# A change to a kernel

A Trainium2 kernel in Tile for eight cores. Each change is traced through the code before it is run; then its result is given, and at the end why.

## The inputs

From the reference program:

~~~python
kernel_name = 'mk_adj_resnorm_d2_adj_r2_83e2f4'
~~~

The reference program's inputs, by name, type and shape, before any split over the cores:

~~~text
x: bfloat16 [16, 512, 384]
adj: bfloat16 [16, 512, 512]
L0_gnn_wq: bfloat16 [384, 384]
L0_gnn_bq: bfloat16 [384]
L0_gnn_wk: bfloat16 [384, 384]
L0_gnn_bk: bfloat16 [384]
L0_gnn_wv: bfloat16 [384, 384]
L0_gnn_bv: bfloat16 [384]
L0_gnn_wo: bfloat16 [384, 384]
L0_gnn_bo: bfloat16 [384]
L0_gnn_w1: bfloat16 [384, 1536]
L0_gnn_b1: bfloat16 [1536]
L0_gnn_w2: bfloat16 [1536, 384]
L0_gnn_b2: bfloat16 [384]
L0_gnn_alpha1: bfloat16 [384]
L0_gnn_gamma1: bfloat16 [384]
L0_gnn_alpha2: bfloat16 [384]
L0_gnn_gamma2: bfloat16 [384]
L1_gnn_Wq: bfloat16 [384, 384]
L1_gnn_Wk: bfloat16 [384, 384]
L1_gnn_Wv: bfloat16 [384, 384]
L1_gnn_bv: bfloat16 [384]
L1_gnn_Wo: bfloat16 [384, 384]
L1_gnn_bo: bfloat16 [384]
~~~

## The kernel

This version passes the check below.

~~~python
import concourse.bass as bass
from concourse import mybir
from concourse.libnrt import PhysicalAddress
from concourse.masks import make_identity
from concourse.replica_groups import get_dma_mask_from_physical, logical_to_physical_core_id
BF = mybir.dt.bfloat16
F32 = mybir.dt.float32
ACT = mybir.ActivationFunctionType
ALU = mybir.AluOpType
PSUM = bass.MemoryType.PSUM
D = 384
N = 512
F = 1536
NB = 2
def input_shard_spec():
    cores = ("core_a", "core_b", "hbm")
    return {"x": (cores, None, None), "adj": (cores, None, None)}
def bcast_row(vec, p=128):
    return vec[:].unsqueeze(0).to_broadcast([p, vec.shape[0]])
class Kernel:
    def __init__(self, tc, ins, outs):
        self.tc, self.nc, self.ins, self.out = tc, tc.nc, ins, outs[0]
    def setup(self, stack):
        tc, nc, ins = self.tc, self.nc, self.ins
        cp = stack.enter_context(tc.tile_pool(name="const", bufs=1))
        self.cp = cp
        self.wk = stack.enter_context(tc.tile_pool(name="work", bufs=2))
        self.ps = stack.enter_context(tc.tile_pool(name="psum", bufs=1, space=PSUM))
        def t(name, shape, dt=BF, tag=None):
            return cp.tile(shape, dt, name=name, tag=tag or name)
        S = nc.sync
        T = S.dma_start_transpose
        self.t = t
        self.xT = [t(f"xT{b}", [128, 3, N], tag=f"xT{b}") for b in range(NB)]
        self.adjT = [t(f"adjT{b}", [128, 4, N]) for b in range(NB)]
        self.xin = [t(f"xin{b}", [128, 4, D], tag=f"x1{b}") for b in range(NB)]
        self.xbo = [t(f"xbo{b}", [128, 4, D], tag=f"xbo{b}") for b in range(NB)]
        self.xg2 = [t(f"xg2{b}", [128, 4, D]) for b in range(NB)]
        def wload(dst, nm, eng=S):
            eng.dma_start(out=dst[:, :, :], in_=ins[nm][:, :].rearrange("(c p) n -> p c n", p=128))
        def col(name, nm, k, eng=S):
            tl = t(name, [128, k])
            eng.dma_start(out=tl[:], in_=ins[nm][:].rearrange("(c p) -> p c", p=128))
            return tl
        def row(name, nm, eng=S):
            tl = t(name, [128, D])
            eng.dma_start(out=tl[:], in_=bcast_row(ins[nm]))
            return tl
        T(out=self.xT[0][:], in_=ins["x"][0])
        raw = {}
        self.wq, self.wk0 = t("wq", [128, 3, 8, 64]), t("wk0", [128, 3, 8, 64])
        for nm, dst in (("L0_gnn_wq", self.wq), ("L0_gnn_wk", self.wk0)):
            raw[nm] = self.wk.tile([128, 3, D], BF, name="wraw", tag="hs", bufs=1) if nm == "L0_gnn_wq" else self.wk.tile(
                [128, 3, D], BF, name="wraw2", tag="xh", bufs=1
            )
            wload(raw[nm], nm, nc.scalar)
            nc.vector.memset(dst[:, :, :, 48:64], 0.0)
            nc.vector.tensor_copy(dst[:, :, :, 0:48], raw[nm][:].rearrange("p c (h e) -> p c h e", h=8))
        self.bq, self.bk = t("bq", [128, 4]), t("bk", [128, 4])
        for dst, nm in ((self.bq, "L0_gnn_bq"), (self.bk, "L0_gnn_bk")):
            nc.vector.memset(dst[:], 0.0)
            v = ins[nm][:].rearrange("(c j e) -> j e c", j=2, e=48)
            for j in range(2):
                nc.gpsimd.dma_start(out=dst[64 * j : 64 * j + 48, :], in_=v[j])
        self.wv, self.wo = t("wv", [128, 3, D]), t("wo", [128, 3, D])
        wload(self.wv, "L0_gnn_wv", nc.scalar)
        T(out=self.adjT[0][:], in_=ins["adj"][0])
        T(out=self.xT[1][:], in_=ins["x"][1])
        T(out=self.adjT[1][:], in_=ins["adj"][1])
        self.l1 = {}
        def l1w(k):
            self.l1[k] = t("L1" + k, [128, 3, D])
            T(out=self.l1[k][:], in_=ins["L1_gnn_" + k][:, :])
        for k in ("Wq", "Wk", "Wv", "Wo"):
            l1w(k)
        for b in range(NB):
            S.dma_start(out=self.xin[b][:], in_=ins["x"][b].rearrange("(t p) d -> p t d", p=128))
        wload(self.wo, "L0_gnn_wo")
        self.bv0 = col("bv0", "L0_gnn_bv", 3)
        self.bo0 = row("bo0", "L0_gnn_bo")
        w12 = t("w12", [128, 12 * N * 2])
        self.w1 = w12[:, 0 : 3 * F].rearrange("p (c f) -> p c f", c=3)
        self.w2 = w12[:, 3 * F : 6 * F].rearrange("p (c f) -> p c f", c=12)
        self.a1c = col("a1c", "L0_gnn_alpha1", 3)
        self.g1c = col("g1c", "L0_gnn_gamma1", 3)
        wload(self.w1, "L0_gnn_w1")
        self.b1 = col("b1", "L0_gnn_b1", 12)
        self.a1r = row("a1r", "L0_gnn_alpha1")
        self.g1r = row("g1r", "L0_gnn_gamma1")
        self.b2r = row("b2r", "L0_gnn_b2")
        wload(self.w2, "L0_gnn_w2")
        self.a2r = row("a2r", "L0_gnn_alpha2")
        self.g2r = row("g2r", "L0_gnn_gamma2")
        self.bv1 = col("bv1", "L1_gnn_bv", 3)
        self.bo1 = row("bo1", "L1_gnn_bo")
        self.ident = t("ident", [128, 128])
        make_identity(nc, self.ident[:])
        self.b1h = t("b1h", [128, 12], F32)
        self.g1b2 = t("g1b2", [128, D])
        self.qT, self.kT, self.v, self.EB = {}, {}, {}, {}
        for b in range(NB):
            self.qT[0, b] = t(f"q0{b}", [128, 4, N], tag=f"q{b}")
            self.kT[0, b] = t(f"k0{b}", [128, 4, N], tag=f"k{b}")
            self.v[0, b] = t(f"v0{b}", [128, 4, 8, 49], tag=f"v{b}")
            nc.gpsimd.memset(self.v[0, b][:, :, :, 48:49], 1.0)
        self.rc = t("rc", [128, NB, 20, 4], F32)
        self.cx, self.x1T, self.x1bo, self.mine = {}, {}, {}, {}
        self.mhalf = t("mhalf", [128, 1], F32)
        nc.gpsimd.memset(self.mhalf[:], -0.5)
    def residuals(self, b):
        nc = self.nc
        if b == 0:
            nc.gpsimd.tensor_scalar(self.b1h[:], self.b1[:], 0.5, None, ALU.mult)
            nc.gpsimd.tensor_tensor(self.g1b2[:], self.g1r[:], self.b2r[:], ALU.add)
        for q in range(4):
            nc.gpsimd.tensor_tensor(self.xbo[b][:, q, :], self.xin[b][:, q, :], self.bo0[:], ALU.add)
            yield
        for q in range(4):
            nc.gpsimd.tensor_tensor(self.xg2[b][:, q, :], self.xin[b][:, q, :], self.g2r[:], ALU.add)
            yield
    def lin(self, shape, dt=F32):
        return self.ps.tile(shape, dt, name="lin", tag="lin", bufs=3)
    def eb(self, l, b):
        nc = self.nc
        self.EB[l, b] = self.t(f"eb{l}{b}", [128, 4, N], tag=f"eb{b}")
        for kt in range(0, 4, 2):
            nc.scalar.activation(
                self.EB[l, b][:, kt : kt + 2, :], self.adjT[b][:, kt : kt + 2, :], ACT.Exp, scale=float(l + 1)
            )
    def qkv0(self, b):
        nc = self.nc
        for c in range(4):
            if c == 1:
                yield from self.vproj(0, b, self.xT[b], self.wv)
            for w, bias, dst in ((self.wq, self.bq, self.qT[0, b]), (self.wk0, self.bk, self.kT[0, b])):
                p = self.lin([128, N])
                for k in range(3):
                    nc.tensor.matmul(p[:], lhsT=w[:, k, 2 * c : 2 * c + 2, :], rhs=self.xT[b][:, k, :], start=k == 0, stop=k == 2)
                nc.vector.tensor_scalar(dst[:, c, :], p[:], bias[:, c : c + 1], None, ALU.add)
                yield
    def vproj(self, l, b, xT, w):
        nc = self.nc
        H, dh = (8, 48) if l == 0 else (12, 32)
        for q in range(4):
            p = self.lin([128, D])
            for k in range(3):
                nc.tensor.matmul(p[:], lhsT=xT[:, k, q * 128 : (q + 1) * 128], rhs=w[:, k, :], start=k == 0, stop=k == 2)
            nc.vector.tensor_copy(self.v[l, b][:, q, :, 0:dh], p[:].rearrange("p (h e) -> p h e", h=H))
            yield
    def qkv1(self, b):
        nc, t = self.nc, self.t
        self.qT[1, b] = t(f"q1{b}", [128, 3, N], tag=f"q{b}")
        self.kT[1, b] = t(f"k1{b}", [128, 3, N], tag=f"k{b}")
        self.v[1, b] = t(f"v1{b}", [128, 4, 12, 33], tag=f"v{b}")
        nc.gpsimd.memset(self.v[1, b][:, :, :, 32:33], 1.0)
        for c in range(3):
            if c == 1:
                yield from self.vproj(1, b, self.x1T[b], self.l1["Wv"])
            for w, dst in ((self.l1["Wq"], self.qT[1, b]), (self.l1["Wk"], self.kT[1, b])):
                p = self.lin([128, N])
                for k in range(3):
                    nc.tensor.matmul(p[:], lhsT=w[:, k, c * 128 : (c + 1) * 128], rhs=self.x1T[b][:, k, :], start=k == 0, stop=k == 2)
                nc.vector.tensor_copy(dst[:, c, :], p[:])
                yield
    def attn(self, l, b):
        nc = self.nc
        H, dh, scale = (8, 48, 48.0**-0.5) if l == 0 else (12, 32, 384.0**-0.5)
        e = dh + 1
        self.cx[l, b] = self.t(f"cx{l}{b}", [128, 4, D], tag=f"cx{b}")
        qT, kT, V, EB, cx = self.qT[l, b], self.kT[l, b], self.v[l, b], self.EB[l, b], self.cx[l, b]
        pend = []
        nstep = 0
        for pr in range(H // 2):
            ctx = self.ps.tile([128, 2, 4, e], F32, name="ctx", tag="ctx", bufs=1)
            if l == 0:
                ch, p0s = pr, (0, 64)
            else:
                ch, p0s = pr // 2, (64 * (pr % 2), 64 * (pr % 2) + 32)
            for kt in range(4):
                sc = self.ps.tile([128, 2, N], F32, name="sc", tag="sc", bufs=2)
                for j, p0 in enumerate(p0s):
                    nc.tensor.matmul(
                        sc[:, j, :], lhsT=kT[p0 : p0 + dh, ch, kt * 128 : (kt + 1) * 128], rhs=qT[p0 : p0 + dh, ch, :], start=True, stop=True
                    )
                pt = self.wk.tile([128, 2, N], BF, name="pt", tag="pt", bufs=5)
                nc.scalar.activation(pt[:], sc[:], ACT.Exp, scale=scale)
                eng = nc.gpsimd if nstep % 5 == 2 else nc.vector
                nstep += 1
                eng.tensor_tensor(pt[:], pt[:], EB[:, kt, :].unsqueeze(1).to_broadcast([128, 2, N]), ALU.mult)
                def av(pt=pt, ctx=ctx, pr=pr, kt=kt):
                    for j in range(2):
                        for q in range(4):
                            nc.tensor.matmul(
                                ctx[:, j, q, :],
                                lhsT=pt[:, j, q * 128 : (q + 1) * 128],
                                rhs=V[:, kt, 2 * pr + j, :],
                                start=(kt == 0 and j == 0 and q == 0),
                                stop=kt == 3,
                                skip_group_check=True,
                            )
                    if kt == 3:
                        h0 = (0 if l == 0 else 8) + 2 * pr
                        rc = self.rc[:, b, h0 : h0 + 2, :]
                        nc.vector.reciprocal(rc, ctx[:, :, :, dh])
                        for j in range(2):
                            h = 2 * pr + j
                            nc.vector.tensor_tensor(
                                cx[:, :, h * dh : (h + 1) * dh],
                                ctx[:, j, :, 0:dh],
                                self.rc[:, b, h0 + j, :].unsqueeze(2).to_broadcast([128, 4, dh]),
                                ALU.mult,
                            )
                pend.append(av)
                if len(pend) > 2:
                    pend.pop(0)()
                yield
        for f in pend:
            f()
            yield
    def transp(self, src, dst, scalars):
        nc = self.nc
        for c in range(3):
            p = self.lin([128, N], BF)
            for q in range(4):
                nc.tensor.transpose(p[:, q * 128 : (q + 1) * 128], src[:, q, c * 128 : (c + 1) * 128], self.ident[:])
            scalars(dst[:, c, :], p[:], c)
            yield
    def post0(self, b):
        nc = self.nc
        cT = self.wk.tile([128, 3, N], BF, name="cT", tag="cT", bufs=1)
        yield from self.transp(
            self.cx[0, b], cT, lambda o, i, c: nc.vector.tensor_scalar(o, i, self.bv0[:, c : c + 1], None, ALU.add)
        )
        xn = self.wk.tile([128, 4, D], BF, name="xn", tag="xn", bufs=1)
        res = self.wk.tile([128, 4, D], BF, name="res", tag="res", bufs=1)
        for q in range(4):
            p = self.lin([128, D])
            for k in range(3):
                nc.tensor.matmul(p[:], lhsT=cT[:, k, q * 128 : (q + 1) * 128], rhs=self.wo[:, k, :], start=k == 0, stop=k == 2)
            r = self.wk.tile([128, D], F32, name="r1", tag="r1", bufs=3)
            nc.vector.tensor_tensor(r[:], p[:], self.xbo[b][:, q, :], ALU.add)
            self.rms(r, xn[:, q, :])
            nc.gpsimd.tensor_tensor(res[:, q, :], xn[:, q, :], self.a1r[:], ALU.mult)
            nc.gpsimd.tensor_tensor(res[:, q, :], res[:, q, :], self.g1b2[:], ALU.add)
            yield
        xh = self.wk.tile([128, 3, N], BF, name="xh", tag="xh", bufs=1)
        yield from self.transp(
            xn,
            xh,
            lambda o, i, c: nc.vector.tensor_scalar(o, i, self.a1c[:, c : c + 1], self.g1c[:, c : c + 1], ALU.mult, ALU.add),
        )
        hs = self.wk.tile([128, 12, N], BF, name="hs", tag="hs", bufs=1)
        for f in range(12):
            p = self.lin([128, N])
            for k in range(3):
                nc.tensor.matmul(p[:], lhsT=self.w1[:, k, f * 128 : (f + 1) * 128], rhs=xh[:, k, :], start=k == 0, stop=k == 2)
            u = self.wk.tile([128, N], F32, name="u", tag="u", bufs=2)
            nc.scalar.activation(u[:], p[:], ACT.Tanh, bias=self.b1h[:, f : f + 1], scale=0.5)
            u1 = self.wk.tile([128, N], BF, name="u1", tag="u1", bufs=3)
            nc.gpsimd.tensor_scalar(u1[:], u[:], 1.0, None, ALU.add)
            nc.vector.scalar_tensor_tensor(hs[:, f, :], p[:], self.b1[:, f : f + 1], u1[:], ALU.add, ALU.mult)
            yield
        x1 = self.t(f"x1{b}", [128, 4, D], tag=f"x1{b}")
        self.x1bo[b] = self.t(f"x1bo{b}", [128, 4, D], tag=f"xbo{b}")
        self.x1T[b] = self.t(f"x1T{b}", [128, 3, N], tag=f"xT{b}")
        for q in range(4):
            p = self.lin([128, D])
            for f in range(12):
                nc.tensor.matmul(p[:], lhsT=hs[:, f, q * 128 : (q + 1) * 128], rhs=self.w2[:, f, :], start=f == 0, stop=f == 11)
                if f == 5:
                    yield
            r = self.wk.tile([128, D], F32, name="r1", tag="r1", bufs=3)
            nc.vector.scalar_tensor_tensor(r[:], p[:], 0.5, res[:, q, :], ALU.mult, ALU.add)
            y = self.wk.tile([128, D], F32, name="y", tag="y", bufs=2)
            rs = self.rstd(r)
            nc.vector.scalar_tensor_tensor(y[:], r[:], rs[:], self.a2r[:], ALU.mult, ALU.mult)
            z = self.wk.tile([128, D], F32, name="z", tag="z", bufs=2)
            nc.vector.tensor_tensor(z[:], y[:], self.xg2[b][:, q, :], ALU.add)
            self.ln(z, x1[:, q, :])
            nc.gpsimd.tensor_tensor(self.x1bo[b][:, q, :], x1[:, q, :], self.bo1[:], ALU.add)
            yield
        yield from self.transp(x1, self.x1T[b], lambda o, i, c: nc.vector.tensor_copy(o, i))
    def rstd(self, r):
        nc = self.nc
        j = self.wk.tile([128, D], BF, name="sqj", tag="sqj", bufs=2)
        ms = self.wk.tile([128, 1], F32, name="ms", tag="ms", bufs=8)
        nc.scalar.activation(j[:], r[:], ACT.Square, scale=float(D) ** -0.5, accum_out=ms[:])
        rs = self.wk.tile([128, 1], F32, name="rs", tag="rs", bufs=8)
        self.rsqrt(rs, ms[:], 1e-6)
        return rs
    def rsqrt(self, rs, var, eps):
        nc = self.nc
        nc.gpsimd.tensor_scalar(rs[:], var, eps, None, ALU.add)
        nc.gpsimd.tensor_tensor(rs[:], rs[:], self.mhalf[:], ALU.pow)
    def rms(self, r, out):
        rs = self.rstd(r)
        self.nc.vector.tensor_scalar(out, r[:], rs[:], None, ALU.mult)
    def ln(self, z, out):
        nc = self.nc
        st = self.wk.tile([128, 6], F32, name="st", tag="st", bufs=4)
        nc.vector.bn_stats(st[:], z[:])
        mv = self.wk.tile([128, 2], F32, name="mv", tag="mv", bufs=4)
        nc.vector.bn_aggr(mv[:], st[:])
        rs = self.wk.tile([128, 1], F32, name="rs", tag="rs", bufs=8)
        self.rsqrt(rs, mv[:, 1:2], 1e-5)
        nc.vector.tensor_scalar(out, z[:], mv[:, 0:1], rs[:], ALU.subtract, ALU.mult)
    def post1(self, b):
        nc = self.nc
        self.mine[b] = mine = self.t(f"mine{b}", [128, 4, D], tag=f"xT{b}")
        cT = self.wk.tile([128, 3, N], BF, name="cT", tag="cT", bufs=1)
        yield from self.transp(
            self.cx[1, b], cT, lambda o, i, c: nc.vector.tensor_scalar(o, i, self.bv1[:, c : c + 1], None, ALU.add)
        )
        for q in range(4):
            p = self.lin([128, D])
            for k in range(3):
                nc.tensor.matmul(p[:], lhsT=cT[:, k, q * 128 : (q + 1) * 128], rhs=self.l1["Wo"][:, k, :], start=k == 0, stop=k == 2)
            z = self.wk.tile([128, D], F32, name="z", tag="z", bufs=2)
            nc.vector.tensor_tensor(z[:], p[:], self.x1bo[b][:, q, :], ALU.add)
            self.ln(z, mine[:, q, :])
            yield
    def gather(self):
        tc, nc = self.tc, self.nc
        E = mybir.EngineType
        every = [self.t(f"every{b}", [128, 8, 4 * D], tag=("every0", "w12")[b]) for b in range(NB)]
        src = [self.mine[b][:].rearrange("p t d -> p (t d)") for b in range(NB)]
        ov = self.out.rearrange("(r b) (t p) d -> b r p t d", b=NB, p=128)
        with tc.collective(replica_groups=[list(range(8))], shared_outs=[e[:] for e in every], sems=NB) as cc:
            for arm in tc.SwitchCoreId([E.Pool, E.SP], n=128):
                rank = arm.logical % 8
                base = arm.logical - rank
                root = phys(base)
                if not rank:
                    cc.wait_entry_barrier(synchronizes=[e[:] for e in every])
                for b in range(NB):
                    if rank:
                        cc.remote_dma(
                            every[b][:, rank, :],
                            src[b],
                            remote_sem=cc.sems[b],
                            pid=root.pnc,
                            routing_id=root.rid,
                            dma_engine_mask=get_dma_mask_from_physical(arm.pa.phys, root.phys),
                        )
                    else:
                        inc = sum(get_dma_mask_from_physical(phys(base + r).phys, root.phys).bit_count() for r in range(1, 8))
                        nc.sync.dma_start(out=ov[b, 0], in_=self.mine[b][:])
                        cc.wait_inc(cc.sems[b], inc, acquire=[every[b][:]])
                        for r in range(1, 8):
                            nc.sync.dma_start(out=ov[b, r], in_=every[b][:, r, :].rearrange("p (t d) -> p t d", t=4))
def phys(logical):
    return PhysicalAddress.from_phys(logical_to_physical_core_id(logical, 0))
def drain(g):
    for _ in g:
        pass
def merge(a, na, b, nb):
    a, b = iter(a), iter(b)
    alive = [True, True]
    while any(alive):
        for i, (g, n) in enumerate(((a, na), (b, nb))):
            for _ in range(n):
                if alive[i]:
                    try:
                        next(g)
                    except StopIteration:
                        alive[i] = False
def chain(*gs):
    for g in gs:
        yield from g
def kernel(tc, ins, outs):
    from contextlib import ExitStack
    with ExitStack() as stack:
        K = Kernel(tc, ins, outs)
        K.setup(stack)
        g = K.qkv0(0)
        for _ in range(6):
            next(g)
        K.eb(0, 0)
        merge(K.attn(0, 0), 4, chain(g, K.qkv0(1)), 5)
        drain(K.residuals(0))
        K.eb(0, 1)
        merge(K.attn(0, 1), 2, chain(K.post0(0), K.qkv1(0)), 5)
        drain(K.residuals(1))
        K.eb(1, 0)
        merge(K.attn(1, 0), 2, chain(K.post0(1), K.qkv1(1)), 4)
        K.eb(1, 1)
        merge(K.attn(1, 1), 3, K.post1(0), 1)
        drain(K.post1(1))
        K.gather()
~~~

## The check

Each version is built for the chip and then run in the instruction-level simulator with its race detector on. The run must end, and the outputs must be finite and agree with the reference within bounds. A version can fail by a data race, a semaphore race, a deadlock, NaN or inf, wrong values, a read of memory that it has not written, or a refusal by the build. The simulator fills memory that was never written with NaN and refuses most reads of bytes that still belong to an earlier tile. Tile gives a tile its slot at its first write; tiles of one tag take their slots in the order in which the code first writes them, while other ready work may be reordered; a deadlock over slots is found when the kernel is built.

## Change 1, to the kernel above

~~~diff
--- before.py
+++ after.py
@@ -12,6 +12,7 @@
 N = 512
 F = 1536
 NB = 2
+HORDER = {2: (0, 1), 4: (0, 2, 1, 3)}
 def input_shard_spec():
     cores = ("core_a", "core_b", "hbm")
     return {"x": (cores, None, None), "adj": (cores, None, None)}
@@ -105,12 +106,16 @@
             nc.gpsimd.memset(self.v[0, b][:, :, :, 48:49], 1.0)
         self.rc = t("rc", [128, NB, 20, 4], F32)
         self.cx, self.x1T, self.x1bo, self.mine = {}, {}, {}, {}
-        self.mhalf = t("mhalf", [128, 1], F32)
+        self.mhalf = t("mhalf", [128, 4], F32)
         nc.gpsimd.memset(self.mhalf[:], -0.5)
+        self.eps5 = t("eps5", [128, 1], F32)
+        nc.gpsimd.memset(self.eps5[:], 1e-5)
+        self.b1f = t("b1f", [128, 12], F32)
     def residuals(self, b):
         nc = self.nc
         if b == 0:
             nc.gpsimd.tensor_scalar(self.b1h[:], self.b1[:], 0.5, None, ALU.mult)
+            nc.gpsimd.tensor_copy(self.b1f[:], self.b1[:])
             nc.gpsimd.tensor_tensor(self.g1b2[:], self.g1r[:], self.b2r[:], ALU.add)
         for q in range(4):
             nc.gpsimd.tensor_tensor(self.xbo[b][:, q, :], self.xin[b][:, q, :], self.bo0[:], ALU.add)
@@ -137,7 +142,7 @@
                 for k in range(3):
                     nc.tensor.matmul(p[:], lhsT=w[:, k, 2 * c : 2 * c + 2, :], rhs=self.xT[b][:, k, :], start=k == 0, stop=k == 2)
                 nc.vector.tensor_scalar(dst[:, c, :], p[:], bias[:, c : c + 1], None, ALU.add)
-                yield
+                yield 1
     def vproj(self, l, b, xT, w):
         nc = self.nc
         H, dh = (8, 48) if l == 0 else (12, 32)
@@ -146,7 +151,7 @@
             for k in range(3):
                 nc.tensor.matmul(p[:], lhsT=xT[:, k, q * 128 : (q + 1) * 128], rhs=w[:, k, :], start=k == 0, stop=k == 2)
             nc.vector.tensor_copy(self.v[l, b][:, q, :, 0:dh], p[:].rearrange("p (h e) -> p h e", h=H))
-            yield
+            yield 1
     def qkv1(self, b):
         nc, t = self.nc, self.t
         self.qT[1, b] = t(f"q1{b}", [128, 3, N], tag=f"q{b}")
@@ -161,94 +166,112 @@
                 for k in range(3):
                     nc.tensor.matmul(p[:], lhsT=w[:, k, c * 128 : (c + 1) * 128], rhs=self.x1T[b][:, k, :], start=k == 0, stop=k == 2)
                 nc.vector.tensor_copy(dst[:, c, :], p[:])
-                yield
+                yield 1
     def attn(self, l, b):
         nc = self.nc
         H, dh, scale = (8, 48, 48.0**-0.5) if l == 0 else (12, 32, 384.0**-0.5)
         e = dh + 1
         self.cx[l, b] = self.t(f"cx{l}{b}", [128, 4, D], tag=f"cx{b}")
         qT, kT, V, EB, cx = self.qT[l, b], self.kT[l, b], self.v[l, b], self.EB[l, b], self.cx[l, b]
-        pend = []
-        nstep = 0
-        for pr in range(H // 2):
-            ctx = self.ps.tile([128, 2, 4, e], F32, name="ctx", tag="ctx", bufs=1)
-            if l == 0:
-                ch, p0s = pr, (0, 64)
-            else:
-                ch, p0s = pr // 2, (64 * (pr % 2), 64 * (pr % 2) + 32)
+        if l == 0:
+            groups = [(c, 0) for c in range(4)]
+            hn, qn, step = 2, 4, 64
+        else:
+            groups = [(c, 2 * h) for c in range(3) for h in range(2)] if b == 0 else [(c, 2 * h) for h in range(2) for c in range(3)]
+            hn, qn, step = 4, 2, 32
+        for c, q0 in groups:
+            ctx = self.ps.tile([128, hn, qn, e], F32, name="ctx", tag="ctx", bufs=1)
+            qs = slice(q0 * 128, (q0 + qn) * 128)
             for kt in range(4):
-                sc = self.ps.tile([128, 2, N], F32, name="sc", tag="sc", bufs=2)
-                for j, p0 in enumerate(p0s):
+                sc = self.ps.tile([128, hn, qn * 128], F32, name="sc", tag="sc", bufs=2)
+                for j in HORDER[hn]:
+                    p0 = j * step
                     nc.tensor.matmul(
-                        sc[:, j, :], lhsT=kT[p0 : p0 + dh, ch, kt * 128 : (kt + 1) * 128], rhs=qT[p0 : p0 + dh, ch, :], start=True, stop=True
+                        sc[:, j, :], lhsT=kT[p0 : p0 + dh, c, kt * 128 : (kt + 1) * 128], rhs=qT[p0 : p0 + dh, c, qs], start=True, stop=True
                     )
-                pt = self.wk.tile([128, 2, N], BF, name="pt", tag="pt", bufs=5)
+                pt = self.wk.tile([128, hn, qn * 128], BF, name="pt", tag="pt", bufs=5)
                 nc.scalar.activation(pt[:], sc[:], ACT.Exp, scale=scale)
-                eng = nc.gpsimd if nstep % 5 == 2 else nc.vector
-                nstep += 1
-                eng.tensor_tensor(pt[:], pt[:], EB[:, kt, :].unsqueeze(1).to_broadcast([128, 2, N]), ALU.mult)
-                def av(pt=pt, ctx=ctx, pr=pr, kt=kt):
-                    for j in range(2):
-                        for q in range(4):
+                eng = nc.gpsimd if self.pos % 5 == 2 and self.pos < 66 else nc.vector
+                eng.tensor_tensor(pt[:], pt[:], EB[:, kt, qs].unsqueeze(1).to_broadcast([128, hn, qn * 128]), ALU.mult)
+                def av(pt=pt, ctx=ctx, c=c, q0=q0, kt=kt):
+                    for j in range(hn):
+                        for q in range(qn):
                             nc.tensor.matmul(
                                 ctx[:, j, q, :],
                                 lhsT=pt[:, j, q * 128 : (q + 1) * 128],
-                                rhs=V[:, kt, 2 * pr + j, :],
+                                rhs=V[:, kt, hn * c + j, :],
                                 start=(kt == 0 and j == 0 and q == 0),
                                 stop=kt == 3,
                                 skip_group_check=True,
                             )
                     if kt == 3:
-                        h0 = (0 if l == 0 else 8) + 2 * pr
-                        rc = self.rc[:, b, h0 : h0 + 2, :]
+                        h0 = (0 if l == 0 else 8) + hn * c
+                        rc = self.rc[:, b, h0 : h0 + hn, q0 : q0 + qn]
                         nc.vector.reciprocal(rc, ctx[:, :, :, dh])
-                        for j in range(2):
-                            h = 2 * pr + j
-                            nc.vector.tensor_tensor(
-                                cx[:, :, h * dh : (h + 1) * dh],
-                                ctx[:, j, :, 0:dh],
-                                self.rc[:, b, h0 + j, :].unsqueeze(2).to_broadcast([128, 4, dh]),
-                                ALU.mult,
-                            )
-                pend.append(av)
-                if len(pend) > 2:
-                    pend.pop(0)()
+                        nc.vector.tensor_tensor(
+                            cx[:, q0 : q0 + qn, hn * c * dh : hn * (c + 1) * dh].rearrange("p q (j e) -> p j q e", j=hn),
+                            ctx[:, :, :, 0:dh],
+                            rc.unsqueeze(3).to_broadcast([128, hn, qn, dh]),
+                            ALU.mult,
+                        )
+                self.pend.append(av)
+                if len(self.pend) > 2:
+                    self.pend.pop(0)()
+                self.pos += 1
                 yield
-        for f in pend:
-            f()
+    def stream(self):
+        self.pend, self.pos = [], 0
+        yield
+        for l in range(2):
+            for b in range(NB):
+                yield from self.attn(l, b)
+        while self.pend:
+            self.pend.pop(0)()
+            self.pos += 1
             yield
-    def transp(self, src, dst, scalars):
-        nc = self.nc
+    def transp(self, src, dst, evac, qs=range(4)):
+        nc = self.nc
+        n = len(qs) * 128
         for c in range(3):
             p = self.lin([128, N], BF)
-            for q in range(4):
-                nc.tensor.transpose(p[:, q * 128 : (q + 1) * 128], src[:, q, c * 128 : (c + 1) * 128], self.ident[:])
-            scalars(dst[:, c, :], p[:], c)
-            yield
+            for i, q in enumerate(qs):
+                nc.tensor.transpose(p[:, i * 128 : (i + 1) * 128], src[:, q, c * 128 : (c + 1) * 128], self.ident[:])
+            evac(dst[:, c, qs[0] * 128 : qs[0] * 128 + n], p[:, 0:n], c)
     def post0(self, b):
         nc = self.nc
         cT = self.wk.tile([128, 3, N], BF, name="cT", tag="cT", bufs=1)
-        yield from self.transp(
-            self.cx[0, b], cT, lambda o, i, c: nc.vector.tensor_scalar(o, i, self.bv0[:, c : c + 1], None, ALU.add)
-        )
+        self.transp(self.cx[0, b], cT, lambda o, i, c: nc.vector.tensor_scalar(o, i, self.bv0[:, c : c + 1], None, ALU.add))
+        yield 2
         xn = self.wk.tile([128, 4, D], BF, name="xn", tag="xn", bufs=1)
         res = self.wk.tile([128, 4, D], BF, name="res", tag="res", bufs=1)
+        r = self.wk.tile([128, 4, D], F32, name="r", tag="r", bufs=2)
+        ms, rs = self.small("ms"), self.small("rs")
         for q in range(4):
             p = self.lin([128, D])
             for k in range(3):
                 nc.tensor.matmul(p[:], lhsT=cT[:, k, q * 128 : (q + 1) * 128], rhs=self.wo[:, k, :], start=k == 0, stop=k == 2)
-            r = self.wk.tile([128, D], F32, name="r1", tag="r1", bufs=3)
-            nc.vector.tensor_tensor(r[:], p[:], self.xbo[b][:, q, :], ALU.add)
-            self.rms(r, xn[:, q, :])
-            nc.gpsimd.tensor_tensor(res[:, q, :], xn[:, q, :], self.a1r[:], ALU.mult)
-            nc.gpsimd.tensor_tensor(res[:, q, :], res[:, q, :], self.g1b2[:], ALU.add)
-            yield
+            nc.vector.tensor_tensor(r[:, q, :], p[:], self.xbo[b][:, q, :], ALU.add)
+            self.sumsq(r[:, q, :], ms[:, q : q + 1])
+            if q % 2:
+                self.rsqrt(rs[:, q - 1 : q + 1], ms[:, q - 1 : q + 1], 1e-6)
+            if q == 3:
+                for i in range(2):
+                    nc.vector.tensor_scalar(xn[:, i, :], r[:, i, :], rs[:, i : i + 1], None, ALU.mult)
+            yield 0.5
+        yield 1
+        for i in range(2, 4):
+            nc.vector.tensor_scalar(xn[:, i, :], r[:, i, :], rs[:, i : i + 1], None, ALU.mult)
+        yield 1
+        for i in range(4):
+            nc.gpsimd.tensor_tensor(res[:, i, :], xn[:, i, :], self.a1r[:], ALU.mult)
+            nc.gpsimd.tensor_tensor(res[:, i, :], res[:, i, :], self.g1b2[:], ALU.add)
         xh = self.wk.tile([128, 3, N], BF, name="xh", tag="xh", bufs=1)
-        yield from self.transp(
+        self.transp(
             xn,
             xh,
             lambda o, i, c: nc.vector.tensor_scalar(o, i, self.a1c[:, c : c + 1], self.g1c[:, c : c + 1], ALU.mult, ALU.add),
         )
+        yield 2
         hs = self.wk.tile([128, 12, N], BF, name="hs", tag="hs", bufs=1)
         for f in range(12):
             p = self.lin([128, N])
@@ -256,134 +279,181 @@
                 nc.tensor.matmul(p[:], lhsT=self.w1[:, k, f * 128 : (f + 1) * 128], rhs=xh[:, k, :], start=k == 0, stop=k == 2)
             u = self.wk.tile([128, N], F32, name="u", tag="u", bufs=2)
             nc.scalar.activation(u[:], p[:], ACT.Tanh, bias=self.b1h[:, f : f + 1], scale=0.5)
-            u1 = self.wk.tile([128, N], BF, name="u1", tag="u1", bufs=3)
-            nc.gpsimd.tensor_scalar(u1[:], u[:], 1.0, None, ALU.add)
-            nc.vector.scalar_tensor_tensor(hs[:, f, :], p[:], self.b1[:, f : f + 1], u1[:], ALU.add, ALU.mult)
-            yield
+            hb = self.wk.tile([128, N], BF, name="hb", tag="hb", bufs=3)
+            nc.scalar.activation(hb[:], p[:], ACT.Identity, bias=self.b1f[:, f : f + 1])
+            nc.vector.scalar_tensor_tensor(hs[:, f, :], u[:], 1.0, hb[:], ALU.add, ALU.mult)
+            yield 0.15
+        yield 1
         x1 = self.t(f"x1{b}", [128, 4, D], tag=f"x1{b}")
         self.x1bo[b] = self.t(f"x1bo{b}", [128, 4, D], tag=f"xbo{b}")
         self.x1T[b] = self.t(f"x1T{b}", [128, 3, N], tag=f"xT{b}")
+        r = self.wk.tile([128, 4, D], F32, name="r", tag="r", bufs=2)
+        ms, rs, rl = self.small("ms"), self.small("rs"), self.small("rl")
+        mv = self.wk.tile([128, 4, 2], F32, name="mv", tag="mv", bufs=3)
+        def mid(qs):
+            for q in qs:
+                nc.vector.scalar_tensor_tensor(r[:, q, :], r[:, q, :], rs[:, q : q + 1], self.a2r[:], ALU.mult, ALU.mult)
+                nc.vector.tensor_tensor(r[:, q, :], r[:, q, :], self.xg2[b][:, q, :], ALU.add)
+                self.stats(r[:, q, :], mv[:, q, :])
+            self.rsqrt(rl[:, qs[0] : qs[0] + 2], mv[:, qs[0] : qs[0] + 2, 1], 1e-5)
+        def fin(qs):
+            for q in qs:
+                nc.vector.tensor_scalar(x1[:, q, :], r[:, q, :], mv[:, q, 0:1], rl[:, q : q + 1], ALU.subtract, ALU.mult)
+                nc.gpsimd.tensor_tensor(self.x1bo[b][:, q, :], x1[:, q, :], self.bo1[:], ALU.add)
         for q in range(4):
             p = self.lin([128, D])
             for f in range(12):
                 nc.tensor.matmul(p[:], lhsT=hs[:, f, q * 128 : (q + 1) * 128], rhs=self.w2[:, f, :], start=f == 0, stop=f == 11)
                 if f == 5:
-                    yield
-            r = self.wk.tile([128, D], F32, name="r1", tag="r1", bufs=3)
-            nc.vector.scalar_tensor_tensor(r[:], p[:], 0.5, res[:, q, :], ALU.mult, ALU.add)
-            y = self.wk.tile([128, D], F32, name="y", tag="y", bufs=2)
-            rs = self.rstd(r)
-            nc.vector.scalar_tensor_tensor(y[:], r[:], rs[:], self.a2r[:], ALU.mult, ALU.mult)
-            z = self.wk.tile([128, D], F32, name="z", tag="z", bufs=2)
-            nc.vector.tensor_tensor(z[:], y[:], self.xg2[b][:, q, :], ALU.add)
-            self.ln(z, x1[:, q, :])
-            nc.gpsimd.tensor_tensor(self.x1bo[b][:, q, :], x1[:, q, :], self.bo1[:], ALU.add)
-            yield
-        yield from self.transp(x1, self.x1T[b], lambda o, i, c: nc.vector.tensor_copy(o, i))
-    def rstd(self, r):
-        nc = self.nc
+                    yield 0.2
+            nc.vector.scalar_tensor_tensor(r[:, q, :], p[:], 0.5, res[:, q, :], ALU.mult, ALU.add)
+            self.sumsq(r[:, q, :], ms[:, q : q + 1])
+            if q % 2:
+                self.rsqrt(rs[:, q - 1 : q + 1], ms[:, q - 1 : q + 1], 1e-6)
+            if q == 2:
+                mid((0, 1))
+            if q == 3:
+                fin((0, 1))
+            yield 0.2
+        yield 1
+        mid((2, 3))
+        yield 2
+        fin((2, 3))
+        yield 1.5
+        self.transp(x1, self.x1T[b], lambda o, i, c: nc.vector.tensor_copy(o, i))
+        yield 1
+    def small(self, nm):
+        return self.wk.tile([128, 4], F32, name=nm, tag=nm, bufs=3)
+    def sumsq(self, r, ms):
         j = self.wk.tile([128, D], BF, name="sqj", tag="sqj", bufs=2)
-        ms = self.wk.tile([128, 1], F32, name="ms", tag="ms", bufs=8)
-        nc.scalar.activation(j[:], r[:], ACT.Square, scale=float(D) ** -0.5, accum_out=ms[:])
-        rs = self.wk.tile([128, 1], F32, name="rs", tag="rs", bufs=8)
-        self.rsqrt(rs, ms[:], 1e-6)
-        return rs
+        self.nc.scalar.activation(j[:], r, ACT.Square, scale=float(D) ** -0.5, accum_out=ms)
     def rsqrt(self, rs, var, eps):
         nc = self.nc
-        nc.gpsimd.tensor_scalar(rs[:], var, eps, None, ALU.add)
-        nc.gpsimd.tensor_tensor(rs[:], rs[:], self.mhalf[:], ALU.pow)
-    def rms(self, r, out):
-        rs = self.rstd(r)
-        self.nc.vector.tensor_scalar(out, r[:], rs[:], None, ALU.mult)
-    def ln(self, z, out):
-        nc = self.nc
+        nc.gpsimd.tensor_scalar(rs, var, eps, None, ALU.add)
+        nc.gpsimd.tensor_tensor(rs, rs, self.mhalf[:, 0 : rs.shape[1]], ALU.pow)
+    def stats(self, z, mv):
         st = self.wk.tile([128, 6], F32, name="st", tag="st", bufs=4)
-        nc.vector.bn_stats(st[:], z[:])
-        mv = self.wk.tile([128, 2], F32, name="mv", tag="mv", bufs=4)
-        nc.vector.bn_aggr(mv[:], st[:])
-        rs = self.wk.tile([128, 1], F32, name="rs", tag="rs", bufs=8)
-        self.rsqrt(rs, mv[:, 1:2], 1e-5)
-        nc.vector.tensor_scalar(out, z[:], mv[:, 0:1], rs[:], ALU.subtract, ALU.mult)
-    def post1(self, b):
-        nc = self.nc
-        self.mine[b] = mine = self.t(f"mine{b}", [128, 4, D], tag=f"xT{b}")
+        self.nc.vector.bn_stats(st[:], z)
+        self.nc.vector.bn_aggr(mv, st[:])
+    def post1(self, b, h, last=False):
+        nc = self.nc
+        if h == 0:
+            self.mine[b] = self.t(f"mine{b}", [128, 4, D], tag=f"xT{b}")
+        mine = self.mine[b]
+        qs = (2 * h, 2 * h + 1)
         cT = self.wk.tile([128, 3, N], BF, name="cT", tag="cT", bufs=1)
-        yield from self.transp(
-            self.cx[1, b], cT, lambda o, i, c: nc.vector.tensor_scalar(o, i, self.bv1[:, c : c + 1], None, ALU.add)
+        self.transp(
+            self.cx[1, b], cT, lambda o, i, c: nc.vector.tensor_scalar(o, i, self.bv1[:, c : c + 1], None, ALU.add), qs
         )
-        for q in range(4):
+        yield 1
+        r = self.wk.tile([128, 4, D], F32, name="r", tag="r", bufs=2)
+        mv = self.wk.tile([128, 4, 2], F32, name="mv", tag="mv", bufs=3)
+        rl = self.small("rl")
+        for q in qs:
             p = self.lin([128, D])
             for k in range(3):
                 nc.tensor.matmul(p[:], lhsT=cT[:, k, q * 128 : (q + 1) * 128], rhs=self.l1["Wo"][:, k, :], start=k == 0, stop=k == 2)
-            z = self.wk.tile([128, D], F32, name="z", tag="z", bufs=2)
-            nc.vector.tensor_tensor(z[:], p[:], self.x1bo[b][:, q, :], ALU.add)
-            self.ln(z, mine[:, q, :])
-            yield
+            nc.vector.tensor_tensor(r[:, q, :], p[:], self.x1bo[b][:, q, :], ALU.add)
+            self.stats(r[:, q, :], mv[:, q, :])
+            yield 1
+        sl = slice(qs[0], qs[0] + 2)
+        if last:
+            nc.scalar.activation(rl[:, sl], mv[:, sl, 1], ACT.Sqrt, bias=self.eps5[:])
+            nc.vector.reciprocal(rl[:, sl], rl[:, sl])
+        else:
+            self.rsqrt(rl[:, sl], mv[:, sl, 1], 1e-5)
+        yield 2
+        for q in qs:
+            nc.vector.tensor_scalar(mine[:, q, :], r[:, q, :], mv[:, q, 0:1], rl[:, q : q + 1], ALU.subtract, ALU.mult)
+        yield 1
     def gather(self):
         tc, nc = self.tc, self.nc
         E = mybir.EngineType
         every = [self.t(f"every{b}", [128, 8, 4 * D], tag=("every0", "w12")[b]) for b in range(NB)]
-        src = [self.mine[b][:].rearrange("p t d -> p (t d)") for b in range(NB)]
         ov = self.out.rearrange("(r b) (t p) d -> b r p t d", b=NB, p=128)
-        with tc.collective(replica_groups=[list(range(8))], shared_outs=[e[:] for e in every], sems=NB) as cc:
+        pieces = ((0, 0, 4), (1, 0, 2), (1, 2, 4))
+        with tc.collective(replica_groups=[list(range(8))], shared_outs=[e[:] for e in every], sems=len(pieces)) as cc:
             for arm in tc.SwitchCoreId([E.Pool, E.SP], n=128):
                 rank = arm.logical % 8
                 base = arm.logical - rank
                 root = phys(base)
                 if not rank:
                     cc.wait_entry_barrier(synchronizes=[e[:] for e in every])
-                for b in range(NB):
+                for i, (b, lo, hi) in enumerate(pieces):
+                    sl = slice(lo * D, hi * D)
                     if rank:
                         cc.remote_dma(
-                            every[b][:, rank, :],
-                            src[b],
-                            remote_sem=cc.sems[b],
+                            every[b][:, rank, sl],
+                            self.mine[b][:, lo:hi, :].rearrange("p t d -> p (t d)"),
+                            remote_sem=cc.sems[i],
                             pid=root.pnc,
                             routing_id=root.rid,
                             dma_engine_mask=get_dma_mask_from_physical(arm.pa.phys, root.phys),
                         )
                     else:
                         inc = sum(get_dma_mask_from_physical(phys(base + r).phys, root.phys).bit_count() for r in range(1, 8))
-                        nc.sync.dma_start(out=ov[b, 0], in_=self.mine[b][:])
-                        cc.wait_inc(cc.sems[b], inc, acquire=[every[b][:]])
+                        nc.sync.dma_start(out=ov[b, 0, :, lo:hi], in_=self.mine[b][:, lo:hi, :])
+                        cc.wait_inc(cc.sems[i], inc, acquire=[every[b][:, :, sl]])
                         for r in range(1, 8):
-                            nc.sync.dma_start(out=ov[b, r], in_=every[b][:, r, :].rearrange("p (t d) -> p t d", t=4))
+                            nc.sync.dma_start(
+                                out=ov[b, r, :, lo:hi], in_=every[b][:, r, sl].rearrange("p (t d) -> p t d", t=hi - lo)
+                            )
 def phys(logical):
     return PhysicalAddress.from_phys(logical_to_physical_core_id(logical, 0))
 def drain(g):
     for _ in g:
         pass
-def merge(a, na, b, nb):
-    a, b = iter(a), iter(b)
-    alive = [True, True]
-    while any(alive):
-        for i, (g, n) in enumerate(((a, na), (b, nb))):
-            for _ in range(n):
-                if alive[i]:
-                    try:
-                        next(g)
-                    except StopIteration:
-                        alive[i] = False
-def chain(*gs):
-    for g in gs:
-        yield from g
 def kernel(tc, ins, outs):
     from contextlib import ExitStack
     with ExitStack() as stack:
         K = Kernel(tc, ins, outs)
         K.setup(stack)
-        g = K.qkv0(0)
-        for _ in range(6):
-            next(g)
+        A = K.stream()
+        next(A)
+        acc = 0.0
+        def run(gen, scale=1.0, limit=99):
+            nonlocal acc
+            for credit in gen:
+                acc += credit * scale
+                while acc >= 1 and K.pos < limit:
+                    acc -= 1
+                    next(A)
+                acc = min(acc, 1.0)
+        def until(pos):
+            while K.pos < pos:
+                next(A)
+        def take(gen, n):
+            for _ in range(n):
+                yield next(gen)
+        q0, q1 = K.qkv0(0), K.qkv0(1)
+        drain(take(q0, 2))
         K.eb(0, 0)
-        merge(K.attn(0, 0), 4, chain(g, K.qkv0(1)), 5)
+        run(take(q0, 4), 0.5, 2)
+        run(take(q0, 2), 1.0, 4)
+        run(take(q0, 2), 1.0, 8)
+        run(take(q0, 2), 1.0, 12)
+        K.eb(0, 1)
+        run(q1, 1.0, 16)
         drain(K.residuals(0))
-        K.eb(0, 1)
-        merge(K.attn(0, 1), 2, chain(K.post0(0), K.qkv1(0)), 5)
+        until(19)
+        run(K.post0(0), 0.8, 32)
+        K.eb(1, 0)
+        q = K.qkv1(0)
+        run(take(q, 6), 0.5, 32)
         drain(K.residuals(1))
-        K.eb(1, 0)
-        merge(K.attn(1, 0), 2, chain(K.post0(1), K.qkv1(1)), 4)
+        until(32)
+        run(take(q, 2), 0.5, 40)
+        run(take(q, 2), 0.5, 48)
+        until(35)
+        run(K.post0(1), 1.0, 56)
         K.eb(1, 1)
-        merge(K.attn(1, 1), 3, K.post1(0), 1)
-        drain(K.post1(1))
+        q = K.qkv1(1)
+        run(q, 0.6, 56)
+        until(59)
+        run(K.post1(0, 0), 1, 80)
+        run(K.post1(0, 1), 1, 80)
+        until(71)
+        run(K.post1(1, 0), 1, 80)
+        until(82)
+        drain(K.post1(1, 1, last=True))
         K.gather()
~~~

### Trace

1. Hunks in order.
 - `HORDER` is new: the order of `j` over heads for `hn` of 2 or 4.
 - `mhalf` becomes [128, 4]; `eps5` [128, 1] and `b1f` [128, 12] are new const tiles; `residuals` copies `b1` into `b1f`.
 - `qkv0`, `vproj` and `qkv1` yield numeric credits.
 - `attn`: layer 1 takes four heads and two query tiles per group. `sc` is [128, hn, qn*128], `ctx` is [128, hn, qn, e], and the context normalisation is one instruction. `pend` and `pos` move to `self`; `stream` chains all four attentions.
 - `transp` becomes a plain call with `qs`.
 - `post0`: `r` [128, 4, D] with 2 slots replaces `r1`, `y`, `z`; `hb` replaces `u1`; `ms`, `rs`, `rl`, `mv` are batched.
 - `post1` works per half, with Sqrt and reciprocal on the last one.
 - `gather` has three pieces and three semaphores. The driver is now `run`, `until`, `take`.

2. New constants. Does anything read `b1f`, `eps5` or `mhalf` before it is written? `drain(K.residuals(0))` precedes `K.post0(0)` and writes `b1f` under `b == 0`. The two memsets are in `setup`. `rsqrt` slices `self.mhalf[:, 0 : rs.shape[1]]` to 2 columns of 4. Closed.

3. Space. `r` takes 2 x 6144 = 12288 bytes, against 4608 + 3072 + 3072 = 10752 for `r1`, `y`, `z`. `hb` equals `u1` in size. Growth is about 1.5 KiB, and the large const and work tiles come to about 202300 bytes, against about 208 KiB. That is more than 5 KiB below the limit. PSUM: `lin` 3 banks; `ctx` 1 (layer 0 is 392 x 4 = 1568 bytes, layer 1 is 264 x 4 = 1056); `sc` 2 slots of 4096 bytes = 4 banks. The total is 8 and fits.

4. Stream positions. Layer 0 has 4 groups x 4 `kt` = 16 per batch, layer 1 has 6 x 4 = 24. The ranges are 0-15, 16-31, 32-55, 56-79. `av` number i runs in step i+2, because `len(self.pend) > 2` first holds at the third append. The two left over take `pos` to 82, which meets `until(82)`.

5. Can a step read q, k or v before it is written? `qkv0` yields 2 + 4 + 2 + 2 + 2 = 12, and the takes are 2, 4, 2, 2, 2. The v projection ends within the take of 4, under limit 2, so no `av` has run. The next take builds chunk 1 under limit 4 (chunk 0 only), then chunk 2 under limit 8, then chunk 3 under limit 12. `q1` drains before position 16. `qkv1` yields 10: the take of 6 covers chunk 0, v and chunk 1.

6. Correction to step 5: six yields are chunk 0 (2) and v (4); chunk 1 is yields 7-8. The next `take(q, 2)` builds it under limit 40, where positions 32-39 use chunk 0. Chunk 2 follows under limit 48. For batch 1, all of `qkv1(1)` is drained under limit 56. `EB[1, 1]` is set before the step from 56. Closed.

7. Are `cx` tiles complete before the post stages? `av` 15 runs in step 17 and `until(19)` precedes `post0(0)`. `av` 31 runs in step 33, before `until(35)`. `av` 55 runs in step 57, before `until(59)`. Half 0 of batch 1 ends at position 67, so its `av` is step 69, before `until(71)`. Half 1 ends with `until(82)`. Closed.

8. Slots. Could a retagged tile wait on a later reader? `qT[1, 0]` takes tag `q0` after positions 0-15; `v[1, 0]` after `av` 15; `eb(1, 1)` after position 31. `x1` takes `xin` after `residuals(b)`. `mine` takes `xT` after `qkv1(b)` has consumed `x1T`. `r` has two slots, and its generators run one after another. No cycle appears.

9. Normalisation operands. The output `"p q (j e) -> p j q e"`, `ctx[:, :, :, 0:dh]` and `rc.unsqueeze(3)` each have three free dims of [hn, qn, dh]. Only one input is in PSUM. `rc` rows end at 8 + 8 + 4 = 20 of 20. Closed.

10. `post0` arithmetic. `hb` = p + b1 and `hs` = (u + 1) * hb, as before. `mid((0, 1))` runs at q = 2, and `rs[:, 0:2]` was made at q = 1. `fin((0, 1))` at q = 3 follows the `rl` that `mid` wrote. `mid` and `fin` see the second `r`, bound before they are defined. `post1` writes and reads the same half of `cT`. Closed.

11. Gather. `cc.sems[i]` is one per piece, so no piece's increments can meet another's wait. Columns `lo * D : hi * D` agree on sender and receiver, and `ov[b, r, :, lo:hi]` is [p, t, d]. How `acquire` treats a partial tile is left out, and no fault is visible.

12. Scores in layer 1. `sc` is [128, 4, 256] fp32, and each head fills 1024 bytes, so heads 0 and 1 lie in the tile's first bank and heads 2 and 3 in its second. The operands are `kT[p0 : p0 + dh, ...]` with `p0 = j * step`: partitions 0, 32, 64, 96 with K = 32. These are four different row tiles. In the version before, each pair had [128, 2, 512], so its two row tiles wrote two different banks.

13. Does `HORDER[4]` = (0, 2, 1, 3) keep the row tiles of one bank apart? The first trip at position 32 issues j=0 (row 0, bank A), j=2 (row 64, bank B), j=1 (row 32, bank A), j=3 (row 96, bank B). Nothing waits between j=0 and j=1; only j=2 sits between them. The Trainium skill's TensorE page measures row tiles starting about 4 ns apart and running together, while 256 columns stream for over 100 ns. So j=1 can start while j=0 still writes bank A, on all four output quadrants.

14. Does queue order close this? The Trainium skill's PSUM page says that different row tiles may not write one PSUM bank at the same time, that software must synchronise them, and that such overlap raises a collision from 4 columns per matmul. Tile gives two TensorE instructions only queue order, and that does not cover different row tiles. `start=True, stop=True` adds no ordering. Position 55 and the last trip at 79 have the same pattern. Layer 0 stays clean: each of its two heads fills a whole bank.

15. Ranking. The only fault found is the pair of row tiles sharing a bank from position 32 on; no wait separates the pair on any schedule. The alternating order spaces issue without synchronising it. Whether the detector flags this overlap is the remaining doubt. The forecast is a PSUM bank conflict between the layer 1 score matmuls.

Verdict before the run: it fails with a data race (chance of passing: 36 in 100).

### Result

The version failed with a data race.

~~~text
concourse.bass_interp.WorkerRaceCondition: Worker process crashed during simulation: 1 (exit code 1), 2 (exit code 1), 3 (exit code 1), 4 (exit code 1), 5 (exit code 1), 6 (exit code 1), 7 (exit code 1), 8 (exit code 1)
Worker 1 raised bass_rust.PsumBankConflict: PSUM bank conflict (core 0): PE WRITE(sc_1164) and the earlier PE WRITE(sc_1164) both use PSUM bank 4, partitions 0-31, and nothing orders them: the earlier instruction is PE instruction #1092 and engine PE is only synchronized with PE instructions through #1072. PSUM collision: two Tensor Engine matmuls from different row tiles (stationary operands at SBUF partitions 0 and 32, tiling mode 32x128) write the same PSUM bank quadrant (partitions 0-127 and 0-127) without ordering. The PE array runs different row tiles of one tiling mode concurrently; on  [cut]
Prior Instruction I-1165 :  PE Matmult out=[dt.float32@sc_1164_set:[[1024, 128], [1, 256]]] in=[dt.bfloat16@q10_1115_set:[[1536, 32], [1, 256]], dt.bfloat16@k10_1116_set:[[1536, 32], [1, 128]]] start_tensor_calc=True stop_tensor_calc=True tile_size=(32, 128) tile_position=(0, 0) ldweights=False  layer=timed_kernel
Current Instruction I-1167 :  PE Matmult out=[dt.float32@sc_1164_set+256:[[1024, 128], [1, 256]]] in=[dt.bfloat16@q10_1115_set+49152:[[1536, 32], [1, 256]], dt.bfloat16@k10_1116_set+49152:[[1536, 32], [1, 128]]] start_tensor_calc=True stop_tensor_calc=True tile_size=(32, 128) tile_position=(32, 0) ldweights=False  layer=timed_kernel
Prior Instruction Traceback:
File "kernel.py", line 445, in kernel
run(take(q, 2), 0.5, 40)
File "kernel.py", line 420, in run
next(A)
File "kernel.py", line 227, in stream
yield from self.attn(l, b)
File "kernel.py", line 189, in attn
nc.ten
~~~

## Trying a fix

Trace steps 12 to 14 already found this fault. The message's I-1165 is j=0 at row tile 0 and I-1167 is j=1 at row tile 32, column 256 of `sc_1164`, bank 4, both from `HORDER[hn]`. The message is cut. The fix tried here gives each bank of a step's `sc` tile a single row tile.

~~~diff
--- before.py
+++ after.py
@@ -13,5 +13,4 @@
 F = 1536
 NB = 2
-HORDER = {2: (0, 1), 4: (0, 2, 1, 3)}
 def input_shard_spec():
     cores = ("core_a", "core_b", "hbm")
@@ -183,27 +182,33 @@
             ctx = self.ps.tile([128, hn, qn, e], F32, name="ctx", tag="ctx", bufs=1)
             qs = slice(q0 * 128, (q0 + qn) * 128)
-            for kt in range(4):
-                sc = self.ps.tile([128, hn, qn * 128], F32, name="sc", tag="sc", bufs=2)
-                for j in HORDER[hn]:
-                    p0 = j * step
-                    nc.tensor.matmul(
-                        sc[:, j, :], lhsT=kT[p0 : p0 + dh, c, kt * 128 : (kt + 1) * 128], rhs=qT[p0 : p0 + dh, c, qs], start=True, stop=True
-                    )
-                pt = self.wk.tile([128, hn, qn * 128], BF, name="pt", tag="pt", bufs=5)
+            nk = 4 // qn
+            for s in range(4):
+                k0, j0 = s // nk * nk, 2 * (s % nk)
+                sc = self.ps.tile([128, 2, nk, qn * 128], F32, name="sc", tag="sc", bufs=2)
+                for i in range(nk):
+                    for j in range(2):
+                        p0, kc = (j0 + j) * step, (k0 + i) * 128
+                        nc.tensor.matmul(
+                            sc[:, j, i, :], lhsT=kT[p0 : p0 + dh, c, kc : kc + 128], rhs=qT[p0 : p0 + dh, c, qs], start=True, stop=True
+                        )
+                pt = self.wk.tile([128, 2, nk, qn * 128], BF, name="pt", tag="pt", bufs=5)
                 nc.scalar.activation(pt[:], sc[:], ACT.Exp, scale=scale)
                 eng = nc.gpsimd if self.pos % 5 == 2 and self.pos < 66 else nc.vector
-                eng.tensor_tensor(pt[:], pt[:], EB[:, kt, qs].unsqueeze(1).to_broadcast([128, hn, qn * 128]), ALU.mult)
-                def av(pt=pt, ctx=ctx, c=c, q0=q0, kt=kt):
-                    for j in range(hn):
-                        for q in range(qn):
-                            nc.tensor.matmul(
-                                ctx[:, j, q, :],
-                                lhsT=pt[:, j, q * 128 : (q + 1) * 128],
-                                rhs=V[:, kt, hn * c + j, :],
-                                start=(kt == 0 and j == 0 and q == 0),
-                                stop=kt == 3,
-                                skip_group_check=True,
-                            )
-                    if kt == 3:
+                eng.tensor_tensor(
+                    pt[:], pt[:], EB[:, k0 : k0 + nk, qs].unsqueeze(1).to_broadcast([128, 2, nk, qn * 128]), ALU.mult
+                )
+                def av(pt=pt, ctx=ctx, c=c, q0=q0, s=s, k0=k0, j0=j0):
+                    for j in range(2):
+                        for i in range(nk):
+                            for q in range(qn):
+                                nc.tensor.matmul(
+                                    ctx[:, j0 + j, q, :],
+                                    lhsT=pt[:, j, i, q * 128 : (q + 1) * 128],
+                                    rhs=V[:, k0 + i, hn * c + j0 + j, :],
+                                    start=(s == 0 and j == 0 and i == 0 and q == 0),
+                                    stop=k0 + i == 3,
+                                    skip_group_check=True,
+                                )
+                    if s == 3:
                         h0 = (0 if l == 0 else 8) + hn * c
                         rc = self.rc[:, b, h0 : h0 + hn, q0 : q0 + qn]
~~~

Each layer 1 step now takes two heads, two key tiles and two query tiles, so a head fills 2 x 256 fp32 columns, one whole bank from one row tile. Bank reuse waits for the exponential. Four steps still cover four heads and four key tiles, and `sc` stays at four banks. The new risks are the four-dimensional broadcast of `EB` and a fault after position 32 that the first one hid, likeliest in `gather`. Chance of passing: 82 in 100.

The patched version passed the check.

The pass confirms the repair at every layer 1 step and, for the simulator, the code that the first fault kept from running, `gather` included; the patched version was not run on a chip. The patch cures the fault: the two heads of a step write different banks, with no added wait. It gives up scoring four heads in one step, but keeps four heads and two query tiles per group. No other printed line needs the mend.

## Why change 1 failed

The rule that decides the case is on the Trainium skill's PSUM page: different row tiles may not write one PSUM bank at the same time, and software has to order them, since queue order is not enough. Before the change each head's 512 fp32 columns filled a whole bank, so the two row tiles of a step never shared one. The rule is the chip's too: that page reports status 1004 for such pairs at 4 or more columns, and these write 256 (this kernel on a chip: not run).

The trace in hindsight. The trace's forecast was right, and steps 12 to 14 decided it.

Step 5 is false where it says "the take of 6 covers chunk 0, v and chunk 1": in `qkv1` six yields are 2 for chunk 0 and 4 for v. Step 6 corrects this with the right count.

The open doubt of step 15, whether the detector flags the overlap, is settled: it does. Step 11 left the treatment of a partial tile in `acquire` open. The failing run does not reach an answer there; the patched version keeps those lines and passes, so the check finds no fault in them.

To carry over. When a change lets several small-K matmuls share an output tile, work out the bank and the row tile (operand start partition) of each. Give different row tiles different banks, as the patch does, or put a wait or an explicit drain between two row tiles of one tiling mode that write the same bank quadrant; alternating the issue order supplies neither.
